# A change to a kernel

A Trainium2 kernel in raw Bass. Each change is traced through the code before it is run; then its result is given, and at the end why.

## The inputs

From the reference program:

~~~python
kernel_name = 'mk_prb_d1_jaxref_r4_e408e8'
_drawn_inputs = setup_inputs
def setup_inputs(seed: int=0):
    np.random.seed(seed)
    _w = jnp.asarray
    def _L0_attn_setup():
        import jax, jax.numpy as jnp
        import numpy as np
        EPS = 0.0001
        key = jax.random.key(seed)
        ks = jax.random.split(key, 8)
        B, S, D, N = (4, 1024, 256, 64)
        return {'tokens': jax.random.normal(ks[0], (B, S, D), dtype=jnp.float32), 'norm_w': jnp.ones((D,), dtype=jnp.float32), 'W_in': jax.random.normal(ks[1], (N, D), dtype=jnp.float32) * (1.0 / np.sqrt(D)), 'b_in': jax.random.normal(ks[2], (N,), dtype=jnp.float32) * 0.02, 'W_out': jax.random.normal(ks[3], (D, N), dtype=jnp.float32) * (1.0 / np.sqrt(N)), 'b_out': jax.random.normal(ks[4], (D,), dtype=jnp.float32) * 0.02, 'W_skip': jax.random.normal(ks[5], (D, D), dtype=jnp.float32) * (1.0 / np.sqrt(D)), 'b_skip': jax.random.normal(ks[6], (D,), dtype=jnp.float32) * 0.02, 'log_decay': jnp.zeros((N,), dtype=jnp.float32)}
    _L0_attn_in = _L0_attn_setup()
    def _L0_ffn_setup():
        import jax, jax.numpy as jnp
        import numpy as np
        B, S, H, I, E = (2, 1024, 256, 128, 8)
        key = jax.random.key(seed)
        ks = jax.random.split(key, 5)
        scale_h = 1.0 / np.sqrt(H)
        scale_i = 1.0 / np.sqrt(I)
        return {'hidden_states': jax.random.normal(ks[0], (B, S, H), dtype=jnp.float32), 'gate_w': jax.random.normal(ks[1], (E, H), dtype=jnp.float32) * scale_h, 'w_gate': jax.random.normal(ks[2], (E, I, H), dtype=jnp.float32) * scale_h, 'w_up': jax.random.normal(ks[3], (E, I, H), dtype=jnp.float32) * scale_h, 'w_down': jax.random.normal(ks[4], (E, H, I), dtype=jnp.float32) * scale_i}
    _L0_ffn_in = _L0_ffn_setup()
    _d = {'L0_attn_tokens': _L0_attn_in['tokens'], 'L0_attn_norm_w': _L0_attn_in['norm_w'], 'L0_attn_W_in': _L0_attn_in['W_in'], 'L0_attn_b_in': _L0_attn_in['b_in'], 'L0_attn_W_out': _L0_attn_in['W_out'], 'L0_attn_b_out': _L0_attn_in['b_out'], 'L0_attn_W_skip': _L0_attn_in['W_skip'], 'L0_attn_b_skip': _L0_attn_in['b_skip'], 'L0_attn_log_decay': _L0_attn_in['log_decay'], 'L0_ffn_gate_w': _L0_ffn_in['gate_w'], 'L0_ffn_w_gate': _L0_ffn_in['w_gate'], 'L0_ffn_w_up': _L0_ffn_in['w_up'], 'L0_ffn_w_down': _L0_ffn_in['w_down']}
    _x0 = _d['L0_attn_tokens']
    _d['L0_attn_tokens'] = jax.random.normal(jax.random.fold_in(jax.random.key(seed), 1), (2, 2048, 256), dtype=_x0.dtype)
    del _x0
    return _d
def setup_inputs(seed=0):
    import zlib
    import numpy as np
    out = dict(_drawn_inputs(seed))
    spreads = {'L0_attn_norm_w': (1.0, 0.2), 'L0_attn_log_decay': (0.0, 0.485)}
    factors = {'L0_attn_b_in': 3.839, 'L0_attn_b_out': 7.522, 'L0_attn_b_skip': 7.031}
    for name, (base, spread) in spreads.items():
        noise = np.random.default_rng([zlib.crc32(name.encode()), seed]).standard_normal(out[name].shape)
        drawn = base * np.exp(spread * noise) if base else spread * noise
        out[name] = jnp.asarray(drawn.astype(out[name].dtype))
    for name, factor in factors.items():
        out[name] = (out[name] * factor).astype(out[name].dtype)
    return out
~~~

## The kernel

This version passes the check below.

~~~python
from contextlib import ExitStack
import concourse.bass as bass
import numpy as np
from concourse import mybir
F32 = mybir.dt.float32
F32R = mybir.dt.float32r
BF16 = mybir.dt.bfloat16
I32 = mybir.dt.int32
ALU = mybir.AluOpType
ACT = mybir.ActivationFunctionType
AX = mybir.AxisListType.X
P = 128
LN_EPS = 1e-5
RMS_EPS = 1e-4
def program(nc, tokens, w_tok_t, norm_w, w_out_t, b_in, b_out, b_skip, log_decay, w_gate_up_t, w_down_t, out):
    TOKENS, D = tokens.shape
    BATCHES = 2
    SEQ = TOKENS // BATCHES
    N = w_out_t.shape[0]
    E = w_down_t.shape[1]
    INNER = w_down_t.shape[0]
    DC = D // P
    PROJ = w_tok_t.shape[1]
    STEPS = SEQ // P
    GROUPS = STEPS // 2
    GROUP_TILES = 2 * BATCHES
    REGION = TOKENS + P
    PAD_BLOCK = E * REGION
    ROW = 2 * D + 16
    ID_COL = 2 * D
    WEIGHT_COL = ID_COL + 1
    X_SCALE_COL = ID_COL + 2
    MEAN_COL = ID_COL + 3
    SETS = 3
    Y_STEPS = 3
    FULL_SLOTS = TOKENS // P
    SLOTS = FULL_SLOTS + E
    RING = 8
    NO_TOKEN = 1 << 20
    PADS = SLOTS
    assert BATCHES * N == P and INNER == P and DC == 2 and PROJ == D + E + N and FULL_SLOTS % RING == 0 and E % RING == 0
    with ExitStack() as ctx:
        def sb(name, shape, dt=F32):
            return ctx.enter_context(nc.sbuf_tensor(name, shape, dt))
        def sem(name):
            return ctx.enter_context(nc.semaphore(name))
        def sems(name, n):
            return [sem(f"{name}{i}") for i in range(n)]
        table = nc.dram_tensor("expert_rows", [PAD_BLOCK + P, ROW], F32).ap()
        ident = sb("ident", [P, P])
        before = sb("before", [P, P], BF16)
        ones = sb("ones", [P, P], BF16)
        rev = sb("rev", [P, E])
        ebase = sb("ebase", [P, E])
        ones_e = sb("ones_e", [P, E])
        restart = sb("restart", [P, E, GROUP_TILES + 1], BF16)
        slot_no = sb("slot_no", [P, FULL_SLOTS])
        slot_row = sb("slot_row", [P, FULL_SLOTS])
        token_ids = sb("token_ids", [P, GROUPS * GROUP_TILES], I32)
        minus_half = sb("minus_half", [P, 2 * GROUP_TILES])
        pad_rows = sb("pad_rows", [P, ROW])
        w_tok = sb("w_tok", [P, DC, PROJ])
        w_tok_hi = sb("w_tok_hi", [P, DC, PROJ], F32R)
        w_tok_lo = sb("w_tok_lo", [P, DC, PROJ], F32R)
        nw = sb("nw", [P, DC])
        w_out = [sb(f"w_out{b}", [P, D]) for b in range(BATCHES)]
        w_out_hi = [sb(f"w_out_hi{b}", [P, D], F32R) for b in range(BATCHES)]
        w_out_lo = [sb(f"w_out_lo{b}", [P, D], F32R) for b in range(BATCHES)]
        bias_in = sb("bias_in", [P, PROJ])
        bias = sb("bias", [P, PROJ], F32R)
        ones_r = sb("ones_r", [P, P], F32R)
        decay = sb("decay", [P, 1])
        w_gu = sb("w_gu", [P, E * DC * 2 * INNER])
        w_dn = sb("w_dn", [P, E * D])
        nothing = sb("nothing", [P, 1])
        func_set = sb("func_set", [P, 1])
        x_all = sb("x_all", [P, GROUPS * GROUP_TILES, D])
        stats = [sb(f"stats{h}", [P, GROUP_TILES, 6]) for h in range(SETS)]
        mean_var = [sb(f"mean_var{h}", [P, GROUP_TILES, 2]) for h in range(SETS)]
        pow_in = [sb(f"pow_in{h}", [P, 2, GROUP_TILES]) for h in range(SETS)]
        pow_out = [sb(f"pow_out{h}", [P, 2, GROUP_TILES]) for h in range(SETS)]
        deviation = [sb(f"deviation{h}", [P, GROUP_TILES]) for h in range(SETS)]
        norm_bias = [sb(f"norm_bias{h}", [P, GROUP_TILES]) for h in range(SETS)]
        half_inv_rms = [sb(f"half_inv_rms{h}", [P, GROUP_TILES]) for h in range(SETS)]
        xT_hi = [sb(f"xT_hi{k}", [P, DC * BATCHES * P], F32R) for k in range(2)]
        xT_lo = [sb(f"xT_lo{k}", [P, DC * BATCHES * P], F32R) for k in range(2)]
        logits = [sb(f"logits{h}", [P, GROUP_TILES, E]) for h in range(SETS)]
        inputs = [sb(f"inputs{h}", [P, GROUP_TILES, N]) for h in range(SETS)]
        state = [sb(f"state{k}", [P, P]) for k in range(2)]
        state_hi = [sb(f"state_hi{k}", [P, P], F32R) for k in range(2)]
        state_lo = [sb(f"state_lo{k}", [P, P], F32R) for k in range(2)]
        row = [sb(f"row{h}", [P, GROUP_TILES, ROW]) for h in range(SETS)]
        top = sb("top", [P, GROUP_TILES])
        top_true = sb("top_true", [P, GROUP_TILES])
        tanh_top = sb("tanh_top", [P, GROUP_TILES])
        is_top = sb("is_top", [P, GROUP_TILES, E])
        cand = sb("cand", [P, GROUP_TILES, E])
        first = sb("first", [P, GROUP_TILES])
        chosen = sb("chosen", [P, E, GROUP_TILES + 1], BF16)
        counted = sb("counted", [P, E, GROUP_TILES + 1], BF16)
        at_all = sb("at_all", [P, E, GROUP_TILES])
        at_own = sb("at_own", [P, E, GROUP_TILES])
        place_f = sb("place_f", [P, GROUP_TILES])
        place = [sb(f"place{h}", [P, GROUP_TILES], I32) for h in range(SETS)]
        count = sb("count", [P, E])
        count_i = sb("count_i", [P, E], I32)
        full_i = sb("full_i", [P, E], I32)
        full = sb("full", [P, E])
        full_end = sb("full_end", [P, E])
        done_e = sb("done_e", [P, FULL_SLOTS, E])
        done_f = sb("done_f", [P, FULL_SLOTS, E])
        slot_e = sb("slot_e", [P, FULL_SLOTS])
        slot_f = sb("slot_f", [P, FULL_SLOTS])
        slot_a = sb("slot_a", [P, FULL_SLOTS])
        slot_b = sb("slot_b", [P, FULL_SLOTS])
        first_row = sb("first_row", [P, SLOTS + E], I32)
        expert_of = sb("expert_of", [P, SLOTS], I32)
        block_in = [sb(f"block_in{u}", [P, ROW]) for u in range(RING)]
        bT = [sb(f"bT{u}", [P, DC * P]) for u in range(2)]
        silu = [sb(f"silu{u}", [P, INNER]) for u in range(2)]
        act = [sb(f"act{u}", [P, INNER]) for u in range(2)]
        aT = [sb(f"aT{u}", [P, P]) for u in range(2)]
        other = [sb(f"other{u}", [P, D]) for u in range(4)]
        result = [sb(f"result{u}", [P, D]) for u in range(RING)]
        banks = ctx.enter_context(nc.psum_tensor("banks", [P, 8, 512], F32))
        bank = [banks[:, i, :] for i in range(8)]
        ps_xT = bank[0]
        ps_uT = bank[7][:, 0:P]
        ps_rank = bank[7][:, P:2 * P]
        def y_bank(h, k):
            return 1 + (2 * h + k) % Y_STEPS * BATCHES
        ps_bT, ps_gu, ps_aT, ps_dn = bank[0:2], bank[2:4], bank[4:6], bank[6:8]
        s_x = sems("x_loaded", SETS)
        s_wtok, s_wout, s_bias, s_nw, s_decay, s_wgu, s_wdn = (
            sem(f"{n}_loaded") for n in ("w_tok", "w_out", "bias", "norm_w", "decay", "w_gate_up", "w_down"))
        s_set = sem("pool_setup")
        s_const = sem("constants_ready")
        s_wready = sem("weights_ready")
        s_bias0 = sem("bias_rows_zeroed")
        s_aset = sem("decay_tanh_and_bias_rounded")
        s_stats = sem("stats_ready")
        s_pow = sem("powers_ready")
        s_coef = sem("coefficients_ready")
        s_xr = sem("normalised_ready")
        s_psxT = sem("transposed_in_psum")
        s_xT = sem("transposed_rounded")
        s_xTlo = sem("transposed_rest_ready")
        s_wtok2 = sem("token_weights_scaled_and_rounded")
        s_y = sem("projected")
        s_lu = sem("logits_and_inputs_ready")
        s_uT = sem("inputs_transposed")
        s_scan = sem("states_ready")
        s_sthi = sem("states_rounded")
        s_stlo = sem("states_rest_ready")
        s_wout2 = sem("output_weights_rounded")
        s_wo = sem("states_projected")
        s_base = sem("base_ready")
        s_top = sem("top_ready")
        s_tanh = sem("tanh_ready")
        s_ch = sem("chosen_ready")
        s_rank = sem("ranks_ready")
        s_go = sem("pool_goes_on")
        s_taken = sem("ranks_taken")
        s_place = sem("places_ready")
        s_sent = sems("rows_sent", SETS)
        s_free = sem("rows_free")
        s_v = sem("vector_order")
        s_cnt = sem("counts_in_psum")
        s_tab = sem("slot_tables_ready")
        s_padblk = sem("pad_block_written")
        s_pad = sem("padding_written")
        s_in = sems("block_loaded", RING)
        s_psbT = sem("block_transposed_in_psum")
        s_bT = sem("block_transposed")
        s_gu = sem("gate_up_ready")
        s_silu = sem("silu_ready")
        s_act = sem("act_ready")
        s_psaT = sem("act_transposed_in_psum")
        s_aT = sem("act_transposed")
        s_dn = sem("down_ready")
        s_other = sem("other_terms_ready")
        s_r = sem("result_ready")
        s_out = sems("result_sent", RING)
        block = ctx.enter_context(nc.Block())
        SPARE_Y = 2 * BATCHES
        SPARE_XT = 2
        SPARE_SCAN = 1
        SPARE_WO = 2 * BATCHES
        SPARE_TAKEN = 1
        SPARE_BASE = Y_STEPS * BATCHES
        SPARE_FREE = SETS
        SPARE_RING = 2
        LOOPED = (GROUPS - 2) // SETS
        STEP_COUNT = 10
        assert GROUPS == SETS * LOOPED + 2
        def over_groups(eng, body):
            with eng.Fori(0, LOOPED) as it:
                for h in range(SETS):
                    body(it * SETS + h, it, h, 2)
            for h in range(2):
                body(SETS * LOOPED + h, LOOPED, h, 1 - h)
        def over_blocks(eng, stages, turn=None):
            most = max(lead for lead, _ in stages)
            if turn:
                turn(0, 2)
            for j in range(-most, 0):
                for lead, step in stages:
                    if j + lead >= 0:
                        step(0, j + lead)
            with eng.Fori(0, SLOTS // RING - 1) as i:
                if turn:
                    turn(i, RING + 2)
                for u in range(RING):
                    for lead, step in stages:
                        step(i, u + lead)
            if turn:
                turn(SLOTS // RING - 1, RING)
            for u in range(RING):
                for lead, step in stages:
                    if u + lead < RING:
                        step(SLOTS // RING - 1, u + lead)
        @block.sync
        def _(sp):
            def load_x(g, it, h):
                if not (isinstance(it, int) and it == 0):
                    sp.wait_ge(s_x[h], 32 * it)
                for b in range(BATCHES):
                    src = tokens[bass.ds(g * 2 * P + b * SEQ, 2 * P), :].rearrange("(k p) d -> p k d", p=P)
                    dst = x_all[:, bass.ds(g * GROUP_TILES, GROUP_TILES), :].rearrange(
                        "p (k b) d -> p b k d", b=BATCHES)[:, b]
                    sp.dma_start(dst, src).then_inc(s_x[h], 16)
            sp.sem_inc(s_free, SPARE_FREE)
            load_x(0, 0, 0)
            sp.dma_start(w_tok[:, :, :], w_tok_t.rearrange("(c p) n -> p c n", p=P)).then_inc(s_wtok, 16)
            sp.dma_start(nw[:, :], norm_w).then_inc(s_nw, 16)
            load_x(1, 0, 1)
            for b in range(BATCHES):
                sp.dma_start(w_out[b][b * N:(b + 1) * N, :], w_out_t).then_inc(s_wout, 16)
            load_x(2, 0, 2)
            for g in range(SETS, GROUPS):
                load_x(g, g // SETS, g % SETS)
            sp.dma_start(w_gu[:, :], w_gate_up_t.rearrange("p e n -> p (e n)")).then_inc(s_wgu, 16)
            sp.dma_start(w_dn[:, :], w_down_t.rearrange("p e n -> p (e n)")).then_inc(s_wdn, 16)
            sp.wait_ge(s_const, 2)
            sp.dma_start(table[PAD_BLOCK:PAD_BLOCK + P, :], pad_rows[:, :]).then_inc(s_padblk, 16)
            def rows_sent(g, it, h, left):
                if left == 2:
                    sp.wait_ge(s_sent[h], (it + 1) * 16 * GROUP_TILES)
                    sp.sem_inc(s_free, 1)
            over_groups(sp, rows_sent)
            def first_rows(i):
                regs = [sp.alloc_register(f"first_row{i if isinstance(i, int) else ''}_{u}") for u in range(RING)]
                sp.load(regs, first_row[0:1, bass.ds(i * RING, RING)])
                return [bass.RuntimeValue.of_register_unchecked(r, min_val=0, max_val=PAD_BLOCK) for r in regs]
            sp.wait_ge(s_tab, 1)
            for h in range(SETS):
                sp.wait_ge(s_sent[h], 16 * GROUP_TILES * len(range(h, GROUPS, SETS)))
            sp.wait_ge(s_padblk, 16)
            def load_blocks(i, reused):
                for u, r in enumerate(first_rows(i)):
                    if reused:
                        sp.wait_ge(s_out[u], i * 16)
                    sp.dma_start(block_in[u][:, :], table[bass.ds(r, P), :]).then_inc(s_in[u], 16)
            load_blocks(0, False)
            for r in first_rows(SLOTS // RING):
                sp.dma_start(table[bass.ds(r, P), :], pad_rows[:, :]).then_inc(s_pad, 16)
            with sp.Fori(1, FULL_SLOTS // RING) as i:
                load_blocks(i, True)
            sp.wait_ge(s_pad, 16 * E)
            with sp.Fori(FULL_SLOTS // RING, SLOTS // RING) as i:
                load_blocks(i, True)
            for u in range(RING):
                sp.wait_ge(s_out[u], 16 * (SLOTS // RING))
        @block.gpsimd
        def _(pool):
            pool.memset(minus_half[:, :], -0.5).then_inc(s_set, 1)
            pool.memset(ident[:, :], 0.0).then_inc(s_set, 1)
            pool.memset(before[:, :], 1.0).then_inc(s_set, 1)
            pool.wait_ge(s_set, 3)
            pool.affine_select(out=ident[:, :], in_=ident[:, :], compare_op=ALU.not_equal, fill=1.0, base=0,
                               pattern=[[-1, P]], channel_multiplier=1).then_inc(s_set, 1)
            pool.affine_select(out=before[:, :], in_=before[:, :], compare_op=ALU.is_gt, fill=0.0, base=0,
                               pattern=[[1, P]], channel_multiplier=-1).then_inc(s_set, 1)
            pool.memset(ones[:, :], 1.0)
            pool.memset(ones_e[:, :], 1.0)
            pool.wait_ge(s_set, 5)
            pool.memset(state[1][:, P - 1:P], 0.0)
            pool.memset(restart[:, :, 1:], 1.0)
            pool.memset(restart[:, :, 0:1], 0.0)
            pool.memset(counted[:, :, GROUP_TILES:], 0.0)
            iota = dict(allow_small_or_imprecise_dtypes=True)
            pool.iota(rev[:, :], pattern=[[-1, E]], base=E, channel_multiplier=0, **iota)
            pool.iota(ebase[:, :], pattern=[[REGION, E]], base=0, channel_multiplier=0, **iota)
            pool.iota(token_ids[:, :], pattern=[[2 * P, GROUPS], [P, 2], [SEQ, BATCHES]], base=0,
                      channel_multiplier=1)
            for h in range(SETS):
                pool.memset(row[h][:, :, MEAN_COL + 1:ROW], 0.0)
            pool.iota(slot_no[:, :], pattern=[[1, FULL_SLOTS]], base=0, channel_multiplier=0, **iota)
            pool.iota(slot_row[:, :], pattern=[[P, FULL_SLOTS]], base=0, channel_multiplier=0, **iota)
            pool.iota(expert_of[:, FULL_SLOTS:SLOTS], pattern=[[1, E]], base=0, channel_multiplier=0).then_inc(s_const, 1)
            pool.memset(pad_rows[:, 0:ID_COL], 0.0)
            pool.memset(pad_rows[:, ID_COL + 1:ROW], 0.0)
            pool.memset(pad_rows[:, ID_COL:ID_COL + 1].bitcast(I32), NO_TOKEN).then_inc(s_const, 1)
            def powers(g, h):
                pool.wait_ge(s_stats, g + 1)
                pool.tensor_tensor(pow_out[h][:, :, :], pow_in[h][:, :, :],
                                   minus_half[:, :].rearrange("p (a t) -> p a t", a=2), ALU.pow).then_inc(s_pow, 1)
            powers(0, 0)
            powers(1, 1)
            def group(g, it, h, left):
                if left == 2:
                    powers(g + 2, (h + 2) % SETS)
                pool.wait_ge(s_place, g + 1)
                for t in range(GROUP_TILES):
                    pool.wait_ge(s_base, g * GROUP_TILES + t + 1 + SPARE_BASE)
                    pool.sem_inc(s_go, 1)
                    pool.indirect_dma_start(table, bass.IndirectOffsetOnAxis(place[h][:, t:t + 1], 0),
                                            row[h][:, t, :], None).then_inc(s_sent[h], 16)
            over_groups(pool, group)
            def send(i, u):
                pool.wait_ge(s_r, i * RING + u + 1 + SPARE_RING)
                pool.sem_inc(s_go, 1)
                pool.indirect_dma_start(
                    out, bass.IndirectOffsetOnAxis(block_in[u][:, ID_COL:ID_COL + 1].bitcast(I32), 0),
                    result[u][:, :], None, bounds_check=TOKENS - 1, oob_is_err=False).then_inc(s_out[u], 16)
            with pool.Fori(0, SLOTS // RING) as i:
                for u in range(RING):
                    send(i, u)
        @block.scalar
        def _(a):
            a.dma_start(decay[0:N, :], log_decay.rearrange("(n o) -> n o", o=1)).then_inc(s_decay, 16)
            a.dma_start(decay[N:2 * N, :], log_decay.rearrange("(n o) -> n o", o=1)).then_inc(s_decay, 16)
            one_row = lambda v: v.rearrange("(o n) -> o n", o=1)
            a.wait_ge(s_bias0, 1)
            for r in (0, P // 2):
                a.dma_start(bias_in[r:r + 1, 0:D], one_row(b_out)).then_inc(s_bias, 16)
                a.dma_start(bias_in[r + 1:r + 2, 0:D], one_row(b_skip)).then_inc(s_bias, 16)
                a.dma_start(bias_in[r:r + 1, D + E:PROJ], one_row(b_in)).then_inc(s_bias, 16)
            a.wait_ge(s_const, 1)
            a.activation(func_set[:, :], minus_half[:, 0:1], ACT.Silu)
            a.wait_ge(s_decay, 32)
            a.activation(decay[:, :], decay[:, :], ACT.Tanh, scale=0.5).then_inc(s_aset, 1)
            a.wait_ge(s_bias, 16 * 6)
            a.activation(bias[:, :], bias_in[:, :], ACT.Copy).then_inc(s_aset, 1)
            a.sem_inc(s_bT, SPARE_RING)
            a.sem_inc(s_aT, SPARE_RING)
            a.sem_inc(s_base, SPARE_BASE)
            def normalise(g, h, k):
                if k == 0:
                    a.wait_ge(s_coef, g + 1)
                    a.wait_ge(s_free, g + 1 - SETS + SPARE_FREE)
                for t in range(k * BATCHES, (k + 1) * BATCHES):
                    ins = a.activation(row[h][:, t, 0:D], x_all[:, bass.ds(g * GROUP_TILES + t, 1), :].rearrange(
                        "p o d -> p (o d)"), ACT.Identity, bias=norm_bias[h][:, t:t + 1],
                        scale=pow_out[h][:, 0, t:t + 1])
                ins.then_inc(s_xr, 1)
            def round_xT(s, k):
                a.wait_ge(s_psxT, s + 1)
                a.wait_ge(s_y, (s - 1) * BATCHES + SPARE_Y)
                a.activation(xT_hi[k][:, :], ps_xT[:, :], ACT.Copy).then_inc(s_xT, 1)
            def copy_lu(s, h, k):
                a.wait_ge(s_y, (s + 1) * BATCHES + SPARE_Y)
                tiles = slice(BATCHES * k, BATCHES * (k + 1))
                y = banks[:, y_bank(h, k):y_bank(h, k) + BATCHES, :]
                a.activation(logits[h][:, tiles, :], y[:, :, D:D + E], ACT.Copy)
                a.activation(inputs[h][:, tiles, :], y[:, :, D + E:PROJ], ACT.Copy).then_inc(s_lu, 1)
            def round_states(s, k):
                a.wait_ge(s_scan, s + 1 + SPARE_SCAN)
                a.activation(state_hi[k][:, :], state[k][:, :], ACT.Copy).then_inc(s_sthi, 1)
            def copy_y(g, h, k):
                for b in range(BATCHES):
                    a.wait_ge(s_wo, (g * 2 + k) * BATCHES + b + 1 + SPARE_WO)
                    a.activation(row[h][:, 2 * k + b, D:2 * D], bank[y_bank(h, k) + b][:, 0:D],
                                 ACT.Copy).then_inc(s_base, 1)
            a.wait_ge(s_wtok2, 1)
            a.activation(w_tok_hi[:, :, :], w_tok[:, :, :], ACT.Copy).then_inc(s_wtok2, 1)
            normalise(0, 0, 0)
            round_xT(0, 0)
            normalise(0, 0, 1)
            a.wait_ge(s_wout, 16 * BATCHES)
            for b in range(BATCHES):
                a.activation(w_out_hi[b][:, :], w_out[b][:, :], ACT.Copy).then_inc(s_wout2, 1)
            copy_lu(0, 0, 0)
            round_xT(1, 1)
            def group(g, it, h, left):
                if left:
                    normalise(g + 1, (h + 1) % SETS, 0)
                round_states(g * 2, 0)
                copy_lu(g * 2 + 1, h, 1)
                if left:
                    round_xT(g * 2 + 2, 0)
                    normalise(g + 1, (h + 1) % SETS, 1)
                copy_y(g, h, 0)
                round_states(g * 2 + 1, 1)
                a.wait_ge(s_top, g + 1)
                a.activation(tanh_top[:, :], top_true[:, :], ACT.Tanh).then_inc(s_tanh, 1)
                if left:
                    copy_lu(g * 2 + 2, (h + 1) % SETS, 0)
                    round_xT(g * 2 + 3, 1)
                copy_y(g, h, 1)
            over_groups(a, group)
            def copy_bT(i, u):
                a.wait_ge(s_psbT, i * RING + u + 1)
                a.wait_ge(s_gu, i * RING + u - 1 + SPARE_RING)
                a.activation(bT[u % 2][:, :], ps_bT[u % 2][:, 0:DC * P], ACT.Copy).then_inc(s_bT, 1)
            def gate(i, u):
                a.wait_ge(s_gu, i * RING + u + 1 + SPARE_RING)
                a.wait_ge(s_act, i * RING + u - 1 + SPARE_RING)
                a.activation(silu[u % 2][:, :], ps_gu[u % 2][:, 0:INNER], ACT.Silu,
                             scale=block_in[u % RING][:, WEIGHT_COL:WEIGHT_COL + 1]).then_inc(s_silu, 1)
            def copy_aT(i, u):
                a.wait_ge(s_psaT, i * RING + u + 1)
                a.wait_ge(s_dn, i * RING + u - 1 + SPARE_RING)
                a.activation(aT[u % 2][:, :], ps_aT[u % 2][:, 0:P], ACT.Copy).then_inc(s_aT, 1)
            over_blocks(a, [(3, copy_bT), (2, gate), (1, copy_aT)])
        @block.tensor
        def _(pe):
            pe.sem_inc(s_y, SPARE_Y)
            pe.sem_inc(s_wo, SPARE_WO)
            pe.sem_inc(s_gu, SPARE_RING)
            pe.sem_inc(s_dn, SPARE_RING)
            def transpose_x(s, h, k):
                pe.wait_ge(s_xr, s + 1)
                pe.wait_ge(s_xTlo, s + SPARE_XT)
                for c in range(DC):
                    for b in range(BATCHES):
                        ins = pe.transpose(ps_xT[:, (c * BATCHES + b) * P:(c * BATCHES + b + 1) * P],
                                           row[h][:, 2 * k + b, c * P:(c + 1) * P], ident[:, :])
                ins.then_inc(s_psxT, 1)
            def project(s, h, k):
                pe.wait_ge(s_xT, s + 1)
                for b in range(BATCHES):
                    pe.wait_ge(s_base, (s - Y_STEPS) * BATCHES + b + 1 + SPARE_BASE)
                    y = bank[y_bank(h, k) + b][:, 0:PROJ]
                    pe.matmul(y, ones_r[:, :], bias[:, :], start=True, stop=False)
                    tile = [slice((c * BATCHES + b) * P, (c * BATCHES + b + 1) * P) for c in range(DC)]
                    for c in range(DC):
                        for w in (w_tok_hi, w_tok_lo):
                            pe.matmul(y, xT_hi[k][:, tile[c]], w[:, c, :], start=False, stop=False)
                    if b == 0:
                        pe.wait_ge(s_xTlo, s + 1 + SPARE_XT)
                    for c in range(DC):
                        ins = pe.matmul(y, xT_lo[k][:, tile[c]], w_tok_hi[:, c, :], start=False, stop=(c == DC - 1))
                    ins.then_inc(s_y, 1)
            def transpose_u(g, h, k):
                s = g * 2 + k
                pe.wait_ge(s_lu, s + 1)
                pe.wait_ge(s_scan, s + SPARE_SCAN)
                if k == 0:
                    pe.wait_ge(s_taken, g + SPARE_TAKEN)
                pe.transpose(ps_uT[:, 0:P], inputs[h][:, 2 * k:2 * k + 2, :].rearrange("p b n -> p (b n)"), ident[:, :]).then_inc(s_uT, 1)
            def project_states(s, h, k):
                pe.wait_ge(s_sthi, s + 1)
                for b in range(BATCHES):
                    y = bank[y_bank(h, k) + b][:, 0:D]
                    for w in (w_out_hi, w_out_lo):
                        pe.matmul(y, state_hi[k][:, :], w[b][:, :], start=False, stop=False, skip_group_check=True)
                    if b == 0:
                        pe.wait_ge(s_stlo, s + 1)
                    pe.matmul(y, state_lo[k][:, :], w_out_hi[b][:, :], start=False, stop=True,
                              skip_group_check=True).then_inc(s_wo, 1)
            pe.wait_ge(s_const, 1)
            transpose_x(0, 0, 0)
            pe.wait_ge(s_wready, 1)
            project(0, 0, 0)
            transpose_x(1, 0, 1)
            def group(g, it, h, left):
                transpose_u(g, h, 0)
                next1 = (h + 1) % SETS
                project(g * 2 + 1, h, 1)
                if left:
                    transpose_x(g * 2 + 2, next1, 0)
                project_states(g * 2, h, 0)
                transpose_u(g, h, 1)
                if left:
                    project(g * 2 + 2, next1, 0)
                    transpose_x(g * 2 + 3, next1, 1)
                pe.wait_ge(s_ch, g + 1)
                pe.wait_ge(s_scan, g * 2 + 2 + SPARE_SCAN)
                ranks = ps_rank[:, 0:E * GROUP_TILES].rearrange("p (e t) -> p e t", e=E)
                pe.matmul(ranks, before[:, :], chosen[:, :, 1:], start=True, stop=False)
                pe.matmul(ranks, ones[:, :], counted[:, :, 0:GROUP_TILES], start=False, stop=True).then_inc(s_rank, 1)
                project_states(g * 2 + 1, h, 1)
            over_groups(pe, group)
            pe.wait_ge(s_taken, GROUPS + SPARE_TAKEN)
            pe.matmul(ps_rank[:, 0:E], ones[:, :], counted[:, :, GROUP_TILES], start=True, stop=True).then_inc(s_cnt, 1)
            pe.wait_ge(s_tab, 1)
            pe.wait_ge(s_wgu, 16)
            pe.wait_ge(s_wdn, 16)
            experts = []
            def load_experts(i, n):
                regs = [pe.alloc_register(f"experts{n}_{u}") for u in range(n)]
                pe.load(regs, expert_of[0:1, bass.ds(i * RING, n)])
                experts[:] = [bass.RuntimeValue.of_register_unchecked(r, min_val=0, max_val=E - 1) for r in regs]
            def transpose_block(i, u):
                pe.wait_ge(s_in[u % RING], i * 16 + (u // RING + 1) * 16)
                pe.wait_ge(s_bT, i * RING + u - 1 + SPARE_RING)
                for c in range(DC):
                    ins = pe.transpose(ps_bT[u % 2][:, c * P:(c + 1) * P], block_in[u % RING][:, c * P:(c + 1) * P],
                                       ident[:, :])
                ins.then_inc(s_psbT, 1)
            def gate_up(i, u):
                pe.wait_ge(s_bT, i * RING + u + 1 + SPARE_RING)
                pe.wait_ge(s_act, i * RING + u - 1 + SPARE_RING)
                for c in range(DC):
                    ins = pe.matmul(ps_gu[u % 2][:, 0:2 * INNER], bT[u % 2][:, c * P:(c + 1) * P],
                                    w_gu[:, bass.ds(experts[u] * (DC * 2 * INNER) + c * 2 * INNER, 2 * INNER)],
                                    start=(c == 0), stop=(c == DC - 1))
                ins.then_inc(s_gu, 1)
            def transpose_act(i, u):
                pe.wait_ge(s_act, i * RING + u + 1 + SPARE_RING)
                pe.wait_ge(s_aT, i * RING + u - 1 + SPARE_RING)
                pe.transpose(ps_aT[u % 2][:, 0:P], act[u % 2][:, :], ident[:, :]).then_inc(s_psaT, 1)
            def down(i, u):
                pe.wait_ge(s_aT, i * RING + u + 1 + SPARE_RING)
                pe.wait_ge(s_r, i * RING + u - 1 + SPARE_RING)
                pe.matmul(ps_dn[u % 2][:, 0:D], aT[u % 2][:, :], w_dn[:, bass.ds(experts[u] * D, D)],
                          start=True, stop=True).then_inc(s_dn, 1)
            over_blocks(pe, [(3, transpose_block), (2, gate_up), (1, transpose_act), (0, down)], load_experts)
        @block.vector
        def _(v):
            v.sem_inc(s_scan, SPARE_SCAN)
            v.sem_inc(s_xTlo, SPARE_XT)
            v.sem_inc(s_taken, SPARE_TAKEN)
            v.sem_inc(s_act, SPARE_RING)
            v.sem_inc(s_r, SPARE_RING)
            step = Step(v, s_v)
            def x_tile(g, t):
                return x_all[:, bass.ds(g * GROUP_TILES + t, 1), :].rearrange("p o d -> p (o d)")
            def statistics(g, it, h):
                v.wait_ge(s_x[h], it * 32 + 32)
                for t in range(GROUP_TILES):
                    ins = v.bn_stats(stats[h][:, t, :], x_tile(g, t))
                return step.mark(ins)
            def mean_variance(h, tiles):
                for t in tiles:
                    ins = v.bn_aggr(mean_var[h][:, t, :], stats[h][:, t, :])
                return ins
            def power_bases(h):
                v.tensor_scalar(pow_in[h][:, 0, :], mean_var[h][:, :, 1], 1.0 + RMS_EPS, LN_EPS * RMS_EPS,
                                ALU.mult, ALU.add)
                v.tensor_scalar(pow_in[h][:, 1, :], mean_var[h][:, :, 1], LN_EPS, None, ALU.add).then_inc(s_stats, 1)
            def all_statistics(g, it, h):
                step.wait(statistics(g, it, h))
                v.memset(nothing[:, :], 0.0)
                step(mean_variance(h, range(GROUP_TILES)))
                power_bases(h)
            def rest_states(s, k):
                v.wait_ge(s_sthi, s + 1)
                v.tensor_tensor(state_lo[k][:, :], state[k][:, :], state_hi[k][:, :].bitcast(F32),
                                ALU.subtract).then_inc(s_stlo, 1)
            def rest_xT(s, k):
                v.wait_ge(s_xT, s + 1)
                v.tensor_tensor(xT_lo[k][:, :], ps_xT[:, :], xT_hi[k][:, :].bitcast(F32),
                                ALU.subtract).then_inc(s_xTlo, 1)
            def coefficients(g, h):
                v.wait_ge(s_pow, g + 1)
                v.scalar_tensor_tensor(norm_bias[h][:, :], mean_var[h][:, :, 0], -1.0, pow_out[h][:, 0, :],
                                       ALU.mult, ALU.mult).then_inc(s_coef, 1)
                m = step.mark(v.tensor_tensor(deviation[h][:, :], pow_in[h][:, 0, :], pow_out[h][:, 0, :], ALU.mult))
                return m
            def half_inverse_rms(h, m):
                step.wait(m)
                v.scalar_tensor_tensor(half_inv_rms[h][:, :], deviation[h][:, :], 0.5, pow_out[h][:, 1, :],
                                       ALU.mult, ALU.mult)
            def columns(g, h):
                v.tensor_copy(row[h][:, :, ID_COL].bitcast(I32), token_ids[:, bass.ds(g * GROUP_TILES, GROUP_TILES)])
                v.tensor_copy(row[h][:, :, MEAN_COL], mean_var[h][:, :, 0])
                v.scalar_tensor_tensor(row[h][:, :, X_SCALE_COL], pow_out[h][:, 1, :], 1.0, deviation[h][:, :],
                                       ALU.add, ALU.mult)
            def scan(s, k):
                v.wait_ge(s_uT, s + 1)
                v.wait_ge(s_wo, (s - 1) * BATCHES + SPARE_WO)
                v.tensor_tensor_scan(state[k][:, :], decay[:, 0:1].to_broadcast([P, P]), ps_uT[:, 0:P],
                                     state[1 - k][:, P - 1:P], ALU.mult, ALU.add).then_inc(s_scan, 1)
            def at_own_rank(g):
                v.wait_ge(s_rank, g + 1)
                v.tensor_tensor(at_all[:, :, :], ps_rank[:, 0:E * GROUP_TILES].rearrange("p (e t) -> p e t", e=E),
                                ebase[:, :].unsqueeze(2).to_broadcast([P, E, GROUP_TILES]),
                                ALU.add).then_inc(s_taken, 1)
                v.wait_ge(s_taken, g + 1 + SPARE_TAKEN)
                return step.mark(v.tensor_tensor(at_own[:, :, :], at_all[:, :, :], chosen[:, :, 1:], ALU.mult))
            def own_place(m):
                step.wait(m)
                return step.mark(v.tensor_reduce(place_f[:, :], at_own[:, :, :].rearrange("p e t -> p t e"), AX,
                                                 ALU.add))
            def places(h, m):
                step.wait(m)
                v.tensor_copy(place[h][:, :], place_f[:, :]).then_inc(s_place, 1)
            v.memset(bias_in[:, :], 0.0).then_inc(s_bias0, 1)
            for b in range(BATCHES):
                v.memset(w_out[b][(1 - b) * N:(2 - b) * N, :], 0.0)
            v.memset(ones_r[:, :].bitcast(F32), 1.0)
            all_statistics(0, 0, 0)
            v.wait_ge(s_wtok, 16)
            v.wait_ge(s_nw, 16)
            for c in range(DC):
                for lo, hi in ((0, D), (D + E, PROJ)):
                    ins = v.tensor_scalar(w_tok[:, c, lo:hi], w_tok[:, c, lo:hi], nw[:, c:c + 1], None, ALU.mult)
            ins.then_inc(s_wtok2, 1)
            v.wait_ge(s_wtok2, 2)
            v.tensor_tensor(w_tok_lo[:, :, :], w_tok[:, :, :], w_tok_hi[:, :, :].bitcast(F32), ALU.subtract)
            v.wait_ge(s_aset, 2)
            v.tensor_scalar(decay[:, :], decay[:, :], 0.5, 0.5, ALU.mult, ALU.add)
            v.tensor_tensor(bias[P // 2:P, :], bias_in[P // 2:P, :], bias[P // 2:P, :].bitcast(F32),
                            ALU.subtract).then_inc(s_wready, 1)
            v.wait_ge(s_const, 1)
            half_inverse_rms(0, coefficients(0, 0))
            all_statistics(1, 0, 1)
            rest_xT(0, 0)
            v.wait_ge(s_wout2, BATCHES)
            for b in range(BATCHES):
                v.tensor_tensor(w_out_lo[b][:, :], w_out[b][:, :], w_out_hi[b][:, :].bitcast(F32), ALU.subtract)
            half_inverse_rms(1, coefficients(1, 1))
            rest_xT(1, 1)
            before_groups = step.n
            def group(g, it, h, left):
                step.begin(g * STEP_COUNT + before_groups)
                next1, next2 = (h + 1) % SETS, (h + 2) % SETS
                by_tile = [P, GROUP_TILES, E]
                scan(g * 2, 0)
                if left == 2:
                    m_stats = statistics(g + 2, it + (h + 2) // SETS, next2)
                rest_states(g * 2, 0)
                if left:
                    rest_xT(g * 2 + 2, 0)
                scan(g * 2 + 1, 1)
                v.wait_ge(s_lu, g * 2 + 2)
                m = step.mark(v.tensor_reduce(top[:, :], logits[h][:, :, :], AX, ALU.max))
                if left == 2:
                    step.wait(m_stats)
                    v.memset(nothing[:, :], 0.0)
                    mean_variance(next2, (0, 1))
                step.wait(m)
                v.tensor_tensor(top_true[:, :], top[:, :], half_inv_rms[h][:, :], ALU.mult).then_inc(s_top, 1)
                m = step.mark(v.tensor_tensor(is_top[:, :, :], logits[h][:, :, :],
                                              top[:, :].unsqueeze(2).to_broadcast(by_tile), ALU.is_ge))
                if left == 2:
                    m_mean = step.mark(mean_variance(next2, (2, 3)))
                step.wait(m)
                m = step.mark(v.tensor_tensor(cand[:, :, :], is_top[:, :, :], rev[:, :].unsqueeze(1).to_broadcast(by_tile),
                                              ALU.mult))
                if left == 2:
                    step.wait(m_mean)
                    power_bases(next2)
                columns(g, h)
                v.tensor_copy(chosen[:, :, 0:1], counted[:, :, GROUP_TILES:])
                step.wait(m)
                m = step.mark(v.tensor_reduce(first[:, :], cand[:, :, :], AX, ALU.max))
                step.wait(m)
                m = step.mark(v.tensor_tensor(chosen[:, :, 1:].rearrange("p e t -> p t e"),
                                              rev[:, :].unsqueeze(1).to_broadcast(by_tile),
                                              first[:, :].unsqueeze(2).to_broadcast(by_tile), ALU.is_equal))
                rest_states(g * 2 + 1, 1)
                step.wait(m)
                v.tensor_tensor_scan(counted[:, :, :].rearrange("p e t -> p (e t)"),
                                     restart[:, :, :].rearrange("p e t -> p (e t)"),
                                     chosen[:, :, :].rearrange("p e t -> p (e t)"), 0.0,
                                     ALU.mult, ALU.add).then_inc(s_ch, 1)
                v.wait_ge(s_tanh, g + 1)
                v.scalar_tensor_tensor(row[h][:, :, WEIGHT_COL], tanh_top[:, :], 1.0, half_inv_rms[h][:, :],
                                       ALU.add, ALU.mult)
                m = at_own_rank(g)
                if left == 2:
                    m_rms = coefficients(g + 2, next2)
                m = own_place(m)
                if left:
                    rest_xT(g * 2 + 3, 1)
                places(h, m)
                if left == 2:
                    half_inverse_rms(next2, m_rms)
                assert left < 2 or step.n == STEP_COUNT, step.n
                step.skip(STEP_COUNT)
            over_groups(v, group)
            step.begin(GROUPS * STEP_COUNT + before_groups)
            v.wait_ge(s_cnt, 1)
            step(v.tensor_copy(count[:, :], ps_rank[:, 0:E]))
            v.tensor_tensor(first_row[:, PADS:PADS + E], count[:, :], ebase[:, :], ALU.add)
            step(v.tensor_copy(count_i[:, :], count[:, :]))
            step(v.tensor_scalar(full_i[:, :], count_i[:, :], 7, None, ALU.arith_shift_right))
            step(v.tensor_copy(full[:, :], full_i[:, :]))
            v.scalar_tensor_tensor(first_row[:, FULL_SLOTS:SLOTS], full[:, :], float(P), ebase[:, :], ALU.mult, ALU.add)
            step(v.tensor_tensor_scan(full_end[:, :], ones_e[:, :], full[:, :], 0.0, ALU.mult, ALU.add))
            by_slot = [P, FULL_SLOTS, E]
            step(v.tensor_tensor(done_e[:, :, :], slot_no[:, :].unsqueeze(2).to_broadcast(by_slot),
                                 full_end[:, :].unsqueeze(1).to_broadcast(by_slot), ALU.is_ge))
            v.tensor_reduce(slot_e[:, :], done_e[:, :, :], AX, ALU.add)
            step(v.tensor_tensor(done_f[:, :, :], done_e[:, :, :], full[:, :].unsqueeze(1).to_broadcast(by_slot),
                                 ALU.mult))
            v.scalar_tensor_tensor(slot_a[:, :], slot_e[:, :], float(REGION), slot_row[:, :], ALU.mult, ALU.add)
            step(v.tensor_reduce(slot_f[:, :], done_f[:, :, :], AX, ALU.add))
            v.tensor_scalar(expert_of[:, 0:FULL_SLOTS], slot_e[:, :], float(E - 1), None, ALU.min)
            step(v.scalar_tensor_tensor(slot_b[:, :], slot_f[:, :], -float(P), slot_a[:, :], ALU.mult, ALU.add))
            v.tensor_scalar(first_row[:, 0:FULL_SLOTS], slot_b[:, :], float(PAD_BLOCK), None,
                            ALU.min).then_inc(s_tab, 1)
            def product(i, u):
                v.wait_ge(s_silu, i * RING + u + 1)
                v.scalar_tensor_tensor(act[u % 2][:, :], ps_gu[u % 2][:, INNER:2 * INNER],
                                       block_in[u % RING][:, WEIGHT_COL:WEIGHT_COL + 1], silu[u % 2][:, :],
                                       ALU.mult, ALU.mult).then_inc(s_act, 1)
            def add_terms(i, u):
                v.wait_ge(s_dn, i * RING + u + 1 + SPARE_RING)
                v.wait_ge(s_other, i * RING + u + 1)
                v.scalar_tensor_tensor(result[u % RING][:, :], ps_dn[u % 2][:, 0:D],
                                       block_in[u % RING][:, MEAN_COL:MEAN_COL + 1], other[u % 4][:, :],
                                       ALU.add, ALU.add).then_inc(s_r, 1)
            def other_terms(i, u):
                v.scalar_tensor_tensor(other[u % 4][:, :], block_in[u % RING][:, 0:D],
                                       block_in[u % RING][:, X_SCALE_COL:X_SCALE_COL + 1],
                                       block_in[u % RING][:, D:2 * D], ALU.mult, ALU.add).then_inc(s_other, 1)
            over_blocks(v, [(2, product), (1, other_terms), (0, add_terms)])
class Step:
    def __init__(self, eng, sem):
        self.eng, self.sem, self.base, self.n = eng, sem, 0, 0
    def begin(self, base):
        self.base, self.n = base, 0
    def mark(self, ins):
        ins.then_inc(self.sem, 1)
        self.n += 1
        return self.base + self.n
    def wait(self, value):
        self.eng.wait_ge(self.sem, value)
    def __call__(self, ins):
        self.wait(self.mark(ins))
    def skip(self, n):
        if self.n < n:
            self.eng.sem_inc(self.sem, n - self.n)
def kernel(L0_attn_tokens, L0_attn_norm_w, L0_attn_W_in, L0_attn_b_in, L0_attn_W_out, L0_attn_b_out,
           L0_attn_W_skip, L0_attn_b_skip, L0_attn_log_decay, L0_ffn_gate_w, L0_ffn_w_gate, L0_ffn_w_up,
           L0_ffn_w_down):
    import concourse.bacc as bacc
    from concourse.bass_utils import run_bass_kernel_spmd
    B, S, D = L0_attn_tokens.shape
    E, I, _ = L0_ffn_w_gate.shape
    w_tok = np.concatenate([np.asarray(w).T for w in (L0_attn_W_skip, L0_ffn_gate_w, L0_attn_W_in)], axis=1)
    w_gu = np.stack([np.asarray(L0_ffn_w_gate), np.asarray(L0_ffn_w_up)], axis=1)
    w_gu = w_gu.reshape(E, 2, I, D // P, P).transpose(4, 0, 3, 1, 2).reshape(P, E, -1)
    arrays = {
        "tokens": np.asarray(L0_attn_tokens).reshape(B * S, D),
        "w_tok_t": w_tok,
        "norm_w": np.asarray(L0_attn_norm_w).reshape(D // P, P).T,
        "w_out_t": np.asarray(L0_attn_W_out).T,
        "b_in": L0_attn_b_in,
        "b_out": L0_attn_b_out,
        "b_skip": L0_attn_b_skip,
        "log_decay": L0_attn_log_decay,
        "w_gate_up_t": w_gu,
        "w_down_t": np.asarray(L0_ffn_w_down).transpose(2, 0, 1),
    }
    arrays = {name: np.ascontiguousarray(a) for name, a in arrays.items()}
    nc = bacc.Bacc("TRN2", target_bir_lowering=False, num_devices=1)
    args = {name: nc.dram_tensor(name, a.shape, F32, kind="ExternalInput").ap() for name, a in arrays.items()}
    out = nc.dram_tensor("out", (B * S, D), F32, kind="ExternalOutput").ap()
    program(nc, **args, out=out)
    r = run_bass_kernel_spmd(nc, [arrays], core_ids=[0])
    return r.results[0]["out"].reshape(B, S, D)
~~~

## The check

Each version is built for the chip and then run in the instruction-level simulator with its race detector on. The run must end, and the outputs must be finite and agree with the reference within bounds. A version can fail by a data race, a semaphore race, a deadlock, NaN or inf, wrong values, a read of memory that it has not written, or a refusal by the build. The simulator fills memory that was never written with NaN and refuses most reads of bytes that still belong to an earlier tile. The race detector takes semaphore waits and drains, with what follows from them, as order. Queue order serves between TensorE's matmuls and transposes, except in the row-tile case below; on another engine it does not order a compute instruction's write after an earlier compute instruction's read, whatever the distance. It also counts as data races, when nothing orders them, two engines on one PSUM bank and 32-partition quadrant, reads included; two matmuls from different row tiles of one tiling mode into one bank and quadrant; and two Pool instructions in which different Q7 cores both read or both write the same 16 partitions, the cores being counted from each operand's start partition. A wait on an engine's compute instruction covers its earlier compute instructions. Most reads of SBUF or PSUM bytes last written under another tensor's name are refused, padding included.

## Change 1, to the kernel above

~~~diff
--- before.py
+++ after.py
@@ -38,7 +38,7 @@
     RING = 8
     NO_TOKEN = 1 << 20
     PADS = SLOTS
-    assert BATCHES * N == P and INNER == P and DC == 2 and PROJ == D + E + N and FULL_SLOTS % RING == 0 and E % RING == 0
+    assert BATCHES * N == P and INNER == P and DC == 2 and PROJ == D + E + N and FULL_SLOTS % RING == 0 and E == RING
     with ExitStack() as ctx:
         def sb(name, shape, dt=F32):
             return ctx.enter_context(nc.sbuf_tensor(name, shape, dt))
@@ -56,7 +56,7 @@
         restart = sb("restart", [P, E, GROUP_TILES + 1], BF16)
         slot_no = sb("slot_no", [P, FULL_SLOTS])
         slot_row = sb("slot_row", [P, FULL_SLOTS])
-        token_ids = sb("token_ids", [P, GROUPS * GROUP_TILES], I32)
+        token_ids = sb("token_ids", [P, GROUPS * GROUP_TILES])
         minus_half = sb("minus_half", [P, 2 * GROUP_TILES])
         pad_rows = sb("pad_rows", [P, ROW])
         w_tok = sb("w_tok", [P, DC, PROJ])
@@ -116,6 +116,7 @@
         first_row = sb("first_row", [P, SLOTS + E], I32)
         expert_of = sb("expert_of", [P, SLOTS], I32)
         block_in = [sb(f"block_in{u}", [P, ROW]) for u in range(RING)]
+        ids = [sb(f"ids{u}", [P, 1], I32) for u in range(RING)]
         bT = [sb(f"bT{u}", [P, DC * P]) for u in range(2)]
         silu = [sb(f"silu{u}", [P, INNER]) for u in range(2)]
         act = [sb(f"act{u}", [P, INNER]) for u in range(2)]
@@ -161,6 +162,7 @@
         s_rank = sem("ranks_ready")
         s_go = sem("pool_goes_on")
         s_taken = sem("ranks_taken")
+        s_reload = sem("block_buffer_free")
         s_place = sem("places_ready")
         s_sent = sems("rows_sent", SETS)
         s_free = sem("rows_free")
@@ -190,6 +192,7 @@
         SPARE_BASE = Y_STEPS * BATCHES
         SPARE_FREE = SETS
         SPARE_RING = 2
+        LEAD_IN = 3
         LOOPED = (GROUPS - 2) // SETS
         STEP_COUNT = 10
         assert GROUPS == SETS * LOOPED + 2
@@ -256,19 +259,23 @@
             for h in range(SETS):
                 sp.wait_ge(s_sent[h], 16 * GROUP_TILES * len(range(h, GROUPS, SETS)))
             sp.wait_ge(s_padblk, 16)
-            def load_blocks(i, reused):
+            def load_blocks(i):
                 for u, r in enumerate(first_rows(i)):
-                    if reused:
-                        sp.wait_ge(s_out[u], i * 16)
+                    if not (isinstance(i, int) and i == 0):
+                        sp.wait_ge(s_r, (i - 1) * RING + u + 1 + SPARE_RING)
+                        sp.sem_inc(s_reload, 1)
+                    turns, v = (i - 1, u - LEAD_IN) if u >= LEAD_IN else (i - 2, u - LEAD_IN + RING)
+                    if not (isinstance(i, int) and turns < 0):
+                        sp.wait_ge(s_out[v], (turns + 1) * 16)
                     sp.dma_start(block_in[u][:, :], table[bass.ds(r, P), :]).then_inc(s_in[u], 16)
-            load_blocks(0, False)
+            load_blocks(0)
             for r in first_rows(SLOTS // RING):
                 sp.dma_start(table[bass.ds(r, P), :], pad_rows[:, :]).then_inc(s_pad, 16)
-            with sp.Fori(1, FULL_SLOTS // RING) as i:
-                load_blocks(i, True)
+            load_blocks(1)
+            with sp.Fori(2, FULL_SLOTS // RING) as i:
+                load_blocks(i)
             sp.wait_ge(s_pad, 16 * E)
-            with sp.Fori(FULL_SLOTS // RING, SLOTS // RING) as i:
-                load_blocks(i, True)
+            load_blocks(FULL_SLOTS // RING)
             for u in range(RING):
                 sp.wait_ge(s_out[u], 16 * (SLOTS // RING))
         @block.gpsimd
@@ -292,7 +299,7 @@
             pool.iota(rev[:, :], pattern=[[-1, E]], base=E, channel_multiplier=0, **iota)
             pool.iota(ebase[:, :], pattern=[[REGION, E]], base=0, channel_multiplier=0, **iota)
             pool.iota(token_ids[:, :], pattern=[[2 * P, GROUPS], [P, 2], [SEQ, BATCHES]], base=0,
-                      channel_multiplier=1)
+                      channel_multiplier=1, **iota)
             for h in range(SETS):
                 pool.memset(row[h][:, :, MEAN_COL + 1:ROW], 0.0)
             pool.iota(slot_no[:, :], pattern=[[1, FULL_SLOTS]], base=0, channel_multiplier=0, **iota)
@@ -300,7 +307,7 @@
             pool.iota(expert_of[:, FULL_SLOTS:SLOTS], pattern=[[1, E]], base=0, channel_multiplier=0).then_inc(s_const, 1)
             pool.memset(pad_rows[:, 0:ID_COL], 0.0)
             pool.memset(pad_rows[:, ID_COL + 1:ROW], 0.0)
-            pool.memset(pad_rows[:, ID_COL:ID_COL + 1].bitcast(I32), NO_TOKEN).then_inc(s_const, 1)
+            pool.memset(pad_rows[:, ID_COL:ID_COL + 1], float(NO_TOKEN)).then_inc(s_const, 1)
             def powers(g, h):
                 pool.wait_ge(s_stats, g + 1)
                 pool.tensor_tensor(pow_out[h][:, :, :], pow_in[h][:, :, :],
@@ -321,7 +328,7 @@
                 pool.wait_ge(s_r, i * RING + u + 1 + SPARE_RING)
                 pool.sem_inc(s_go, 1)
                 pool.indirect_dma_start(
-                    out, bass.IndirectOffsetOnAxis(block_in[u][:, ID_COL:ID_COL + 1].bitcast(I32), 0),
+                    out, bass.IndirectOffsetOnAxis(ids[u][:, :], 0),
                     result[u][:, :], None, bounds_check=TOKENS - 1, oob_is_err=False).then_inc(s_out[u], 16)
             with pool.Fori(0, SLOTS // RING) as i:
                 for u in range(RING):
@@ -412,7 +419,9 @@
                 a.wait_ge(s_psaT, i * RING + u + 1)
                 a.wait_ge(s_dn, i * RING + u - 1 + SPARE_RING)
                 a.activation(aT[u % 2][:, :], ps_aT[u % 2][:, 0:P], ACT.Copy).then_inc(s_aT, 1)
-            over_blocks(a, [(3, copy_bT), (2, gate), (1, copy_aT)])
+            def copy_ids(i, u):
+                a.activation(ids[u % RING][:, :], block_in[u % RING][:, ID_COL:ID_COL + 1], ACT.Copy)
+            over_blocks(a, [(LEAD_IN, copy_bT), (2, gate), (1, copy_ids), (1, copy_aT)])
         @block.tensor
         def _(pe):
             pe.sem_inc(s_y, SPARE_Y)
@@ -516,7 +525,7 @@
                 pe.wait_ge(s_r, i * RING + u - 1 + SPARE_RING)
                 pe.matmul(ps_dn[u % 2][:, 0:D], aT[u % 2][:, :], w_dn[:, bass.ds(experts[u] * D, D)],
                           start=True, stop=True).then_inc(s_dn, 1)
-            over_blocks(pe, [(3, transpose_block), (2, gate_up), (1, transpose_act), (0, down)], load_experts)
+            over_blocks(pe, [(LEAD_IN, transpose_block), (2, gate_up), (1, transpose_act), (0, down)], load_experts)
         @block.vector
         def _(v):
             v.sem_inc(s_scan, SPARE_SCAN)
@@ -564,7 +573,7 @@
                 v.scalar_tensor_tensor(half_inv_rms[h][:, :], deviation[h][:, :], 0.5, pow_out[h][:, 1, :],
                                        ALU.mult, ALU.mult)
             def columns(g, h):
-                v.tensor_copy(row[h][:, :, ID_COL].bitcast(I32), token_ids[:, bass.ds(g * GROUP_TILES, GROUP_TILES)])
+                v.tensor_copy(row[h][:, :, ID_COL], token_ids[:, bass.ds(g * GROUP_TILES, GROUP_TILES)])
                 v.tensor_copy(row[h][:, :, MEAN_COL], mean_var[h][:, :, 0])
                 v.scalar_tensor_tensor(row[h][:, :, X_SCALE_COL], pow_out[h][:, 1, :], 1.0, deviation[h][:, :],
                                        ALU.add, ALU.mult)
~~~

### Trace

1. Hunks in order.
- Assert: `E == RING`, both 8.
- `token_ids` becomes F32 [128, 32].
- New `ids[u]`, eight [P, 1] I32 tensors.
- New semaphore `s_reload`.
- `LEAD_IN = 3`.
- `load_blocks(i)`: waits on `s_r`, increments `s_reload`, waits on `s_out[v]` with a shifted index, then loads `block_in[u]`; trips 0, 1 and 4 are static, 2 to 3 looped.
- Pool: float iota for `token_ids`, float pad id, scatter offsets from `ids[u]`.
- ScalarE: `copy_ids` at lead 1, before `copy_aT`.
- TensorE: the lead 3 is named.
- VectorE: `columns` copies F32 to F32.

2. Constants: TOKENS 4096, GROUPS 8, ROW 528, REGION 4224, PAD_BLOCK 33792, FULL_SLOTS 32, SLOTS 40, RING 8. The assert holds, and pad slots are exactly trip 4, so `load_blocks(FULL_SLOTS // RING)` covers slots 32 to 39. Slots 8 to 31 come from trips 1, 2 and 3. All 40 are loaded.

3. Do the ids survive as floats? Token ids reach 4095 and the pad id is 1048576.0, both exact in fp32. `a.activation(ids..., ACT.Copy)` computes in fp32 and writes int32 to SBUF, with whole values. The offsets are 0 to 4095 or 1048576, and `bounds_check=TOKENS - 1, oob_is_err=False` drops the latter. `row[h][:, :, ID_COL]` is written by `columns` before the rows are sent, as F32. Values are sound.

4. Is `ids[u]` written before Pool uses it? For block n, `send` waits for `s_r` at n+1+2. `add_terms(n)` waits for `s_dn`, `down(n)` waits for `s_aT` of n, and `copy_aT(n)` follows `copy_ids(n)` on ScalarE. A wait on an engine's compute instruction covers its earlier compute ones, so the read after write is closed by `pe.wait_ge(s_aT, i * RING + u + 1 + SPARE_RING)`.

5. Is `block_in[u]` free when reloaded? Load m waits for `s_r >= (i - 1) * RING + u + 1 + 2`, the result of block m-8. That result stands after VectorE's product, other terms and add for the block, after `down(m-8)`, hence after `copy_ids(m-8)`, `gate(m-8)` and the transpose. Pool no longer reads this buffer. For i=1, u=0 the wait is 3: two spare plus block 0's result. Ordered.

6. What does the `s_out` wait name? For u >= 3 it is turn i-1, v = u-3; for u < 3 it is turn i-2, v = u+5. Both are block m-11. Trip 1: u=0,1,2 give turns -1 and skip; u=3 waits `s_out[0] >= 16`; u=7 waits `s_out[4] >= 16`. Trip 2: u=0 waits `s_out[5] >= 16`, block 5 = 16-11. Trip 4: u=7 waits `s_out[4] >= 64`, block 28 = 39-11. The counts are reachable.

7. Is `result[u]` safe with that looser wait? `add_terms(n+8)` waits for `s_dn` of n+8. TensorE issues `down(n+8)` at j=n+8, after `transpose_block(n+11)`, which waits for `s_in` of load n+11. That load waited for send n. For n=0: `add_terms(8)` comes after load 11, which waited `s_out[0] >= 16`. The result buffer is ordered. Near the end j+3 passes 39, but n+8=39 means send 31; `down(39)` stands after transpose 39 only, whose load waited for send 28. Hence the last blocks need their own look: step 8.

8. Tail: for j=37, 38, 39 no `transpose_block` follows, since `u + lead < RING` fails. `add_terms(37)` writes `result[5]`, last read by send 29. Load 39 waited for send 28; load 38 for 27. Who waits for sends 29, 30 and 31 before those writes? SP's only later waits are the final `sp.wait_ge(s_out[u], 16 * (SLOTS // RING))`, which nothing else follows. VectorE, TensorE and ScalarE wait on no `s_out`. Send 29 was issued by Pool after `s_r` of block 29, and Pool signals only `s_go` and `s_out`; nobody waits on `s_go`. So the write of `result[5]` by block 37 has no order after the DMA of block 29 that reads it. The same holds for 38 against 30 and 39 against 31. The same gap also lets send 37's increments of `s_out[5]` overlap send 29's.

9. `ids[u]` as a write after read: `copy_ids(n+8)` is issued at j=n+7, after `copy_bT(n+10)` and `gate(n+9)`. `copy_bT(n+10)` waits for TensorE's transpose of n+10, which waits for load n+10, which waited for send n-1. Numbers for n=0: `copy_ids(0, 8)` writes `ids[0]`. It follows `copy_bT(0, 10)`, with `s_psbT >= 11`; the transpose waits `s_in[2] >= 32`, which is load 10 in trip 1 with u=2, where turns is -1 and no `s_out` wait is issued. The first `s_out` wait, `s_out[0] >= 16`, belongs to load 11, after load 10 on SP.

10. Could another chain order it? `gate(9)` waits for `s_gu` of block 9 and `s_act` of block 7. Those lead back to VectorE and TensorE, which wait on no Pool signal in this phase. Load 10's `s_r` wait covers block 2's result, not Pool's reading of `ids[0]` for send 0. Whether the offsets are read by the Pool cores or later by the DMA makes no difference: neither moment is signalled to ScalarE except by `s_out[0]`. In a middle trip, n=12: `copy_ids(20)` follows load 22, which waited for send 11, not 12. The offset is one block short on every trip.

11. Semaphore checks. `s_in[u]` for load m+8 follows `s_r` of m, so after TensorE's wait. In the steady part send n+8 follows SP's wait for send n. No deadlock: load m needs result m-8 and send m-11, and result m-8 needs loads only up to m-5. `s_reload` has no waiter. `ids` holds 32 bytes of data per partition. The float iota and memset are SBUF writes on Pool, legal.

12. Weighing. The first fault met is `copy_ids(8)` overwriting `ids[0]` with no order after the indirect DMA of block 0 reads it, on every schedule as far as the semaphores go. Later come the unordered `result[5..7]` writes of blocks 37 to 39. The values would likely be right, since eight blocks separate the accesses, but the detector goes by order. The forecast is a data race.

Verdict before the run: it fails with a data race (chance of passing: 8 in 100).

### Result

The version failed with a data race.

~~~text
RaceCondition: Single-core race (core 0)
WRITE(ids0) without proper synchronization with prior op READ(ids0) that updates result_sent0 to 16, but this WRITE only waited on result_sent0 >= 0.
Prior Instruction I-632 :  PL DMACopy out=[dt.float32@out_set:[[256, 4096], [1, 256]]] in=[dt.float32@result0_set:[[256, 128], [1, 256]], dt.int32@ids0_set:[[1, 128], [1, 1]], R[Pool_val_4095_630]] queue=qPoolDynamic mode=Copy oob_is_err=False cce_op=AluOpType.bypass single_packet=False ant_dge_precooked=False  update:S[result_sent0]+=16
Current Instruction I-1202 : ACT Activation out=[dt.int32@ids0_set:[[1, 128], [1, 1]]] in=[dt.float32@block_in0_set+512:[[528, 128], [1, 1]], 0, 1, 0] func=ActivationFunctionType.Copy 
~~~

## Trying a fix

Step 9 found this: the WRITE of `ids0`, I-1202 on ScalarE, is `copy_ids(0, 8)`. The prior READ, Pool's I-632, is block 0's scatter, whose `result_sent0` 16 ScalarE never inherits. Step 8's tail gap needs mending too, for both `ids` and `result`.

~~~diff
--- before.py
+++ after.py
@@ -265,5 +265,6 @@
                         sp.wait_ge(s_r, (i - 1) * RING + u + 1 + SPARE_RING)
                         sp.sem_inc(s_reload, 1)
-                    turns, v = (i - 1, u - LEAD_IN) if u >= LEAD_IN else (i - 2, u - LEAD_IN + RING)
+                    lag = LEAD_IN - 1
+                    turns, v = (i - 1, u - lag) if u >= lag else (i - 2, u - lag + RING)
                     if not (isinstance(i, int) and turns < 0):
                         sp.wait_ge(s_out[v], (turns + 1) * 16)
@@ -421,4 +422,6 @@
                 a.activation(aT[u % 2][:, :], ps_aT[u % 2][:, 0:P], ACT.Copy).then_inc(s_aT, 1)
             def copy_ids(i, u):
+                if isinstance(i, int) and i > 0:
+                    a.wait_ge(s_out[u % RING], i * 16)
                 a.activation(ids[u % RING][:, :], block_in[u % RING][:, ID_COL:ID_COL + 1], ACT.Copy)
             over_blocks(a, [(LEAD_IN, copy_bT), (2, gate), (1, copy_ids), (1, copy_aT)])
~~~

Load m now waits for send m-10, so `copy_ids(n)`, after `copy_bT(n+2)`, inherits send n-8. In the tail, blocks 33 to 39 wait directly for 64 on `s_out[u]`; `s_aT` carries that order to `add_terms`, and to the next send's increment. No wait is for zero, and send n-8 needs nothing from block n, so a deadlock looks unlikely. The risk left is a fault elsewhere in the change, such as the conversion of the ids to int32. Chance of passing: 86 in 100.

The patched version passed the check.

The pass bears out both edits together; neither was run alone, nor was the patched version run on a chip. "ScalarE never inherits" is too wide: it does later, through `copy_bT` for block 11; it does not before I-1202. The patch cures the fault. It gives up one block of the loads' freedom, m-11 becoming m-10. Of the direct waits, those of blocks 33 to 37 repeat order already present.

## Why change 1 failed

The deciding rule is the checker's: only waits and drains, with what follows from them, order a write after another engine's read. The Trainium skill (the architecture overview) likewise says that engines are independent and that unsynced access to the same memory is a hazard.

Before the change the scatter took its offsets from `block_in[u]` itself, and `sp.wait_ge(s_out[u], i * 16)` held the reload until the send of eight blocks earlier had finished. The same wait, passed on through `s_in[u]`, TensorE and `s_dn`, protected `result[u]`. A chip could be harmed if Pool lagged by about eight blocks, scattering rows by the wrong ids.

The trace in hindsight. The forecast of a data race was right. Steps 9 and 10 decided it.

Step 10 is false in one phrase: "The offset is one block short on every trip". At the tail, `copy_ids` for 38 and 39 follows only load 39, which waited for send 28, while sends 30 and 31 are needed: two and three short. That is why the repair has its second edit.

The failing run reports only `ids0`, so it does not test step 8's second fault, the writes of `result[5..7]` by blocks 37 to 39, which the code supports. The patched version lacks it: load 39 waits for send 29, and the added waits for sends 30 and 31 precede `copy_aT`, on which `down` waits.

To carry over. When a DMA's offsets move from a loaded buffer to a reused copy and the loader's completion wait is loosened, follow the copy's write back to the exact send it waits for, at the first reuse and again at the pipeline tail, where the leading stage is gone.
